# A change to a kernel

A Trainium2 kernel in raw Bass. Each change is traced through the code before it is run; then its result is given, and at the end why.

## The inputs

From the reference program:

~~~python
kernel_name = 'mk_flamingo_gated_d4_seqx_r4_b9c0dd'
~~~

The reference program's inputs, by name, type and shape:

~~~text
x: float32 [4, 1024, 256]
ctx_768: float32 [4, 77, 192]
mask_BxS2_bk0: bool [4, 77]
g_xattn: float32 [4]
g_ffn: float32 [4]
L0_xattn_ln_x_g: float32 [192]
L0_xattn_ln_x_b: float32 [192]
L0_xattn_ln_l_g: float32 [256]
L0_xattn_ln_l_b: float32 [256]
L0_xattn_qn_g: float32 [64]
L0_xattn_kn_g: float32 [64]
L0_xattn_Wq: float32 [256, 256]
L0_xattn_Wkv: float32 [512, 192]
L0_xattn_Wlkv: float32 [512, 256]
L0_xattn_Wo: float32 [256, 256]
L0_xattn_bo: float32 [256]
L0_ffn_router_w: float32 [256, 8]
L0_ffn_router_b: float32 [8]
L0_ffn_expert_w: float32 [8, 256, 256]
L0_ffn_expert_b: float32 [8, 256]
L1_xattn_Wq: float32 [256, 256]
L1_xattn_bq: float32 [256]
L1_xattn_Wk: float32 [192, 256]
L1_xattn_bk: float32 [256]
L1_xattn_Wv: float32 [192, 256]
L1_xattn_bv: float32 [256]
L1_xattn_Wo: float32 [256, 256]
L1_xattn_bo: float32 [256]
L1_ffn_gate_w: float32 [256, 8]
L1_ffn_w1: float32 [8, 256, 128]
L1_ffn_w2: float32 [8, 128, 256]
L1_ffn_w3: float32 [8, 256, 128]
L2_xattn_Wq: float32 [256, 1024]
L2_xattn_Wkv: float32 [192, 2048]
L2_xattn_Wproj: float32 [1024, 256]
L2_xattn_bproj: float32 [256]
L2_ffn_kernel: float32 [256, 256]
L2_ffn_bias: float32 [256]
L2_ffn_a: float32 [256, 16]
L2_ffn_b: float32 [16, 256]
L3_xattn_Wq: float32 [256, 256]
L3_xattn_bq: float32 [256]
L3_xattn_Wk: float32 [192, 256]
L3_xattn_bk: float32 [256]
L3_xattn_Wv: float32 [192, 256]
L3_xattn_bv: float32 [256]
L3_xattn_W1: float32 [256, 512]
L3_xattn_b1: float32 [512]
L3_xattn_W2: float32 [512, 256]
L3_xattn_b2: float32 [256]
L3_ffn_router_w: float32 [8, 256]
L3_ffn_w1: float32 [8, 256, 1024]
L3_ffn_b1: float32 [8, 1024]
L3_ffn_w2: float32 [8, 1024, 256]
L3_ffn_b2: float32 [8, 256]
~~~

## The kernel

This version passes the check below. Parts that the changes do not touch are left out, as marked.

~~~python
from contextlib import ExitStack, contextmanager
import concourse.bass as bass
from concourse import mybir
F32 = mybir.dt.float32
BF16 = mybir.dt.bfloat16
U8 = mybir.dt.uint8
U32 = mybir.dt.uint32
ALU = mybir.AluOpType
ACT = mybir.ActivationFunctionType
AX = mybir.AxisListType
P = 128
B, S, D = 4, 1024, 256
T = S // P
DK = D // P
BLK = 512
NB = S // BLK
TB = BLK // P
M = 77
# ... lines 19 to 21 left out
H0, DH0 = 4, 64
H1, DH1 = 16, 16
H2, DH2 = 16, 64
G = DK
HG = H1 // G
GM = HG * M
CH = [(c * P, min(P, GM - c * P)) for c in range((GM + P - 1) // P)]
# ... lines 29 to 44 left out
def flamingo_kernel(nc, a, out, upto=8):
    ctx = ExitStack()
    with ctx:
        named = []
        def sb(name, shape, dt=F32, stack=ctx):
            named.append(name)
            name = name if stack is ctx else f"{name}_{len(named)}"
            return stack.enter_context(nc.sbuf_tensor(name, shape, dt))
        def sem(name):
            return ctx.enter_context(nc.semaphore(name))
        psum = ctx.enter_context(nc.psum_tensor("psum", [P, 8 * 512], F32))
        def bank(i, n=512):
            return psum[:, 512 * i:512 * i + n]
# ... lines 58 to 64 left out
        def stage(name, count):
# ... lines 66 to 70 left out
                def _(sp):
                    sp.sem_clear(range(old[0].num, old[-1].num + 1))
# ... lines 73 to 76 left out
        ident = sb("ident", [P, P])
        ones_bf = sb("ones_bf", [1, P], BF16)
        ones_f = sb("ones_f", [P, P])
        upper = sb("upper", [P, P])
        cols = sb("cols", list(a["cols"].shape))
        rows = sb("rows", list(a["rows"].shape))
        tg = sb("tg", [P, 8])
        neg_half = sb("neg_half", [P, 16])
        rank = sb("rank", [P, T, E])
# ... lines 86 to 92 stand in the diff
        slot = sb("slot", [P, B * T], U32)
        prob = sb("prob", [P, B * T])
        taken = sb("taken", [P, E])
        x = sb("x", [P, T, D])
        xn = sb("xn", [P, T, D])
        xT = sb("xT", [P, DK, S])
        ctxT = sb("ctxT", [P, 2, M])
        cnT = sb("cnT", [P, 2, M])
        ctx_rep = sb("ctx_rep", [P, 2, GM])
        zeros = xn
        arena = ExitStack()
        ctx.enter_context(arena)
        def wsb(name, shape):
            return arena.enter_context(nc.sbuf_tensor(name, shape, F32))
        w0_qkv = wsb("w0_qkv", [P, DK, 3 * D])
        w0_ckv = wsb("w0_ckv", [P, 2, 2 * D])
# ... lines 109 to 131 left out
        def col(name, k=0):
            return cols[:, COLS[name] + k:COLS[name] + k + 1]
        def row(name):
            return rows[:, ROWS[name] * D:(ROWS[name] + 1) * D]
        def load(eng, group, *pairs):
            loads[group] = (sem("load_" + group), 16 * len(pairs))
            for dst, src in pairs:
                eng.dma_start(dst, src).then_inc(loads[group][0], 16)
# ... lines 140 to 146 left out
        with stage("prepare", 9) as (block, (zeroed, selected, tanhed, maxed, absmax, scaled,
                                              rounded, gates, cleared)):
            quant_tmp = ExitStack()
# ... lines 150 to 152 left out
            def _(sp):
# ... lines 154 to 156 left out
                load(sp, "w0", *chunked(w0_qkv, a["w0_qkv"]), *chunked(w0_ckv, a["w0_ckv"]),
# ... lines 158 to 174 left out
                sp.wait_ge(cleared, 1)
# ... lines 176 to 180 left out
            def _(pool):
                n = [0]
                def fill(ap, value):
                    pool.memset(ap, value).then_inc(zeroed, 1)
                    n[0] += 1
                fill(ident[:, :], 0.0)
                fill(upper[:, :], 1.0)
# ... lines 188 to 194 stand in the diff
                fill(neg_half[:, :], -0.5)
                fill(taken[:, :], 0.0)
                fill(ctxT[:, :, :], 1.0)
                for e in range(E):
                    fill(rank[:, :, e:e + 1], float(E - e))
                pool.wait_ge(zeroed, n[0])
                def choose(ap, op, value, base, pattern, mult):
                    pool.affine_select(out=ap, in_=ap, compare_op=op, fill=value, base=base, pattern=pattern,
                                       channel_multiplier=mult).then_inc(selected, 1)
                choose(ident[:, :], ALU.not_equal, 1.0, 0, [[-1, P]], 1)
                choose(upper[:, :], ALU.is_ge, 0.0, 0, [[1, P]], -1)
                choose(head_of_feature[:, :], ALU.is_ge, 0.0, 0, [[-DH1, HG]], 1)
# ... lines 207 to 215 stand in the diff
                pool.partition_all_reduce(kscale[:, 1:2], kscale[:, 0:1], P,
                                          bass.bass_isa.ReduceOp.max).then_inc(absmax, 1)
            @block.scalar
            def _(act):
                loaded(act, "cols")
                act.activation(tg[:, :], cols[:, COLS["gates"]:COLS["gates"] + 8], ACT.Tanh).then_inc(tanhed, 1)
            @block.vector
            def _(dve):
                dve.memset(zeros[:, :, :], 0.0).then_inc(cleared, 1)
                loaded(dve, "rows")
                dve.wait_ge(tanhed, 1)
                for name, g in GATED:
                    dve.tensor_scalar(row(name), row(name), tg[:, g:g + 1], None, ALU.mult).then_inc(gates, 1)
                loaded(dve, "kern")
                dve.tensor_reduce(kscale[:, 0:1], kern[:, :, :], AX.XY, ALU.max,
                                  apply_absolute_value=True).then_inc(maxed, 1)
                dve.wait_ge(absmax, 1)
                dve.tensor_scalar(kscale[:, 2:3], kscale[:, 1:2], 1.0 / 7.0, None, ALU.mult).then_inc(scaled, 1)
                dve.wait_ge(scaled, 1)
                dve.reciprocal(kscale[:, 3:4], kscale[:, 2:3]).then_inc(scaled, 1)
                dve.wait_ge(scaled, 2)
                dve.tensor_scalar(wq8[:, :, :], kern[:, :, :], kscale[:, 3:4], None, ALU.mult).then_inc(scaled, 1)
# ... lines 238 to 245 left out
                dve.tensor_scalar(wq8[:, :, :], wq8[:, :, :], kscale[:, 2:3], None, ALU.mult).then_inc(rounded, 1)
            quant_tmp.close()
        def tiles_of(c):
            return range(c * TB, (c + 1) * TB)
        def tok(t):
            return slice(t * P, (t + 1) * P)
        def blk(c):
            return slice(c * BLK, (c + 1) * BLK)
        def norm_stage(name, bias_row=None, double=False):
            with stage(name, 10) as (block, (stated, varied, added, powed, normed, turned, evac,
                                             biased, s2, s3)), ExitStack() as tmp:
# ... lines 257 to 261 left out
                def _(dve):
                    for r in range(rounds):
                        src = x if r == 0 else xn
                        if r:
                            dve.wait_ge(normed, T * r)
                        for t in range(T):
                            dve.bn_stats(st[:, t, :], src[:, t, :]).then_inc(stated, 1)
# ... lines 269 to 271 left out
                        dve.wait_ge(powed, r + 1)
                        for t in range(T):
                            dve.tensor_scalar(xn[:, t, :], src[:, t, :], mv[:, t, 0:1], rs[:, 1, t:t + 1],
                                              ALU.subtract, ALU.mult).then_inc(normed, 1)
                @block.gpsimd
                def _(pool):
                    for r in range(rounds):
# ... lines 279 to 281 left out
                        pool.tensor_tensor(rs[:, 1, :], rs[:, 0, :], neg_half[:, 0:T], ALU.pow).then_inc(powed, 1)
# ... lines 283 to 288 left out
                def _(pe):
                    for c in range(NB):
                        for t in tiles_of(c):
                            pe.wait_ge(normed, T * (rounds - 1) + t + 1)
                            for k in range(DK):
                                pe.transpose(bank(DK * c + k)[:, tok(t % TB)], xn[:, t, tok(k)],
                                             ident[:, :]).then_inc(turned, 1)
                @block.scalar
                def _(act):
                    for c in range(NB):
                        act.wait_ge(turned, DK * TB * (c + 1))
                        for k in range(DK):
                            if double:
                                act.activation(xT[:, k, blk(c)], bank(DK * c + k), ACT.Identity,
                                               bias=col("ln_l_b", k), scale=col("ln_l_g", k)).then_inc(evac, 1)
                            else:
                                act.activation(xT[:, k, blk(c)], bank(DK * c + k), ACT.Copy).then_inc(evac, 1)
        def project_stage(name, o_tok, w, group, chunks, gate, c0=0, count=T):
            with stage(name, 4) as (block, (turned, evac, summed, updated)), ExitStack() as tmp:
# ... lines 308 to 310 left out
                def _(pe):
                    loaded(pe, group)
                    def turn_tile(t):
                        if t >= 2:
                            pe.wait_ge(evac, per * (t - 1))
                        for k in range(chunks):
                            pe.transpose(bank(per * (t % 2) + k // 4)[:, tok(k % 4)], o_tok[:, t, tok(k)],
                                         ident[:, :]).then_inc(turned, 1)
# ... lines 319 to 341 left out
                def _(dve):
                    for t in range(count):
                        dve.wait_ge(summed, t + 1)
                        dve.scalar_tensor_tensor(out=x[:, c0 + t, :], in0=bank(6 + t % 2, D), scalar=tg[:, gate:gate + 1],
                                                 in1=x[:, c0 + t, :], op0=ALU.mult, op1=ALU.add).then_inc(updated, 1)
        def load_stage(b):
            with stage("load", 11) as (block, (xs, cs, ms, stated, added, powed, normed, masked, turned,
# ... lines 349 to 367 left out
                def _(dve):
# ... lines 369 to 372 left out
                    dve.wait_ge(powed, 1)
                    dve.tensor_scalar(c_nrm[:, :], c_tok[:, :], mv[:, 0:1], rs[:, 1:2], ALU.subtract,
                                      ALU.mult).then_inc(normed, 1)
                    dve.wait_ge(ms, 32)
                    dve.tensor_scalar(mask_col[:, :], col_u8[:, :], 1.0, LOW, ALU.subtract,
                                      ALU.mult).then_inc(masked, 1)
                    dve.tensor_scalar(mask_row[:, :], row_u8[:, :], 1.0, LOW, ALU.subtract,
                                      ALU.mult).then_inc(masked, 1)
                    dve.wait_ge(evac, 2)
                    dve.tensor_copy(ctx_rep[:, 0, :].rearrange("p (h m) -> p h m", m=M),
                                    ctxT[:, 0, :].unsqueeze(1).to_broadcast([P, HG, M])).then_inc(rep, 1)
                    dve.tensor_copy(ctx_rep[0:C1 + 1, 1, :].rearrange("p (h m) -> p h m", m=M),
                                    ctxT[0:C1 + 1, 1, :].unsqueeze(1).to_broadcast([C1 + 1, HG, M])
                                    ).then_inc(rep, 1)
                @block.gpsimd
                def _(pool):
                    pool.wait_ge(stated, 2)
                    pool.tensor_scalar(rs[:, 0:1], mv[:, 1:2], EPS, None, ALU.add).then_inc(added, 1)
                    pool.wait_ge(added, 1)
                    pool.tensor_tensor(rs[:, 1:2], rs[:, 0:1], neg_half[0:M, 0:1], ALU.pow).then_inc(powed, 1)
                @block.tensor
                def _(pe):
                    pe.wait_ge(cs, 16)
                    pe.transpose(bank(0, M), c_tok[:, 0:P], ident[0:M, 0:M])
                    pe.transpose(bank(1, M)[0:C1, :], c_tok[:, P:C], ident[0:M, 0:M]).then_inc(turned, 1)
                    pe.wait_ge(normed, 1)
                    pe.transpose(bank(2, M), c_nrm[:, 0:P], ident[0:M, 0:M])
                    pe.transpose(bank(3, M)[0:C1, :], c_nrm[:, P:C], ident[0:M, 0:M]).then_inc(turned, 1)
                @block.scalar
                def _(act):
                    act.wait_ge(turned, 1)
                    act.activation(ctxT[:, 0, :], bank(0, M), ACT.Copy).then_inc(evac, 1)
                    act.activation(ctxT[0:C1, 1, :], bank(1, M)[0:C1, :], ACT.Copy).then_inc(evac, 1)
                    act.wait_ge(turned, 2)
                    act.activation(cnT[:, 0, :], bank(2, M), ACT.Identity, bias=col("ln_x_b", 0),
                                   scale=col("ln_x_g", 0)).then_inc(evac, 1)
                    act.activation(cnT[0:C1, 1, :], bank(3, M)[0:C1, :], ACT.Identity,
                                   bias=col("ln_x_b", 1)[0:C1, :], scale=col("ln_x_g", 1)[0:C1, :]).then_inc(evac, 1)
        NK0 = T + 1
        KEYS0 = S + M
# ... lines 413 to 425 stand in the diff
                    def turn_tile(j):
# ... lines 427 to 447 stand in the diff
                                mm = pe.matmul(bank(2 + j % 2, D), xT[:, k, tok(j)], w0_qkv[:, k, 2 * D:3 * D],
                                               start=(k == 0), stop=(k == DK - 1))
# ... lines 450 to 495 stand in the diff
                        h = 0 if j < T else H0
# ... lines 497 to 511 stand in the diff
                        pool.wait_ge(summed, j + 1)
                        pool.tensor_scalar(fl[0:n, j, h:], ss[0:n, j, h:], 1.0 / DH0, 1e-16, ALU.mult,
                                           ALU.max).then_inc(floored, 1)
# ... lines 515 to 542 stand in the diff
                                           start=True, stop=(w == 512))
# ... lines 544 to 639 stand in the diff
            chain(dve.tensor_reduce(best, value, AX.X, ALU.max))
            chain(dve.tensor_tensor(onehot, value, over(best), ALU.is_equal))
            chain(dve.tensor_tensor(onehot, onehot, rank[:, :, :], ALU.mult))
            chain(dve.tensor_reduce(order, onehot, AX.X, ALU.max))
            chain(dve.tensor_tensor(onehot, onehot, over(order), ALU.is_equal))
        def over(v):
            return v.unsqueeze(2).to_broadcast([P, T, E])
# ... lines 647 to 654 left out
        def moe0_stage():
            with stage("moe0", 10) as (block, (logged, centred, exped, step, weighted, turned, wt_ready,
                                               mm_done, added, bias_done)), ExitStack() as tmp:
# ... lines 658 to 663 left out
                PAIRS = E // 2
                NBK = 5
                @block.tensor
                def _(pe):
                    loaded(pe, "e0")
                    for t in range(T):
                        for k in range(DK):
                            mm = pe.matmul(bank(6)[:, E * t:E * (t + 1)], xT[:, k, tok(t)], r0[:, k, :],
                                           start=(k == 0), stop=(k == DK - 1))
                    mm.then_inc(logged, 1)
                    for t in range(T):
                        for p in range(PAIRS):
# ... lines 676 to 678 left out
                            for k in range(DK):
                                mm = pe.matmul(bank(n % NBK), xT[:, k, tok(t)], e0[:, k, 512 * p:512 * (p + 1)],
                                               start=(k == 0), stop=(k == DK - 1))
                            mm.then_inc(mm_done, 1)
                        if t == 0:
# ... lines 684 to 687 left out
                            mm.then_inc(turned, 1)
# ... lines 689 to 695 left out
                def _(act):
                    act.wait_ge(centred, 1)
                    act.activation(ex[:, :, :], lg[:, :, :], ACT.Exp).then_inc(exped, 1)
                    act.wait_ge(turned, 1)
# ... lines 700 to 734 left out
        def moe1_stage():
            with stage("moe1", 12) as (block, (logged, centred, exped, step, weighted, up_done, silued, gated_h,
# ... lines 737 to 746 left out
                PAIRS = E // 2
                N = T * PAIRS
# ... lines 749 to 788 left out
                def _(act):
# ... lines 790 to 792 left out
                    def evacuate(n):
                        act.wait_ge(turned, n + 1)
                        if n >= 2:
                            act.wait_ge(down, n - 1)
                        act.activation(gT[:, n % 2, :, :], bank(3 + n % 2, D).rearrange("p (i q) -> p i q", q=P),
                                       ACT.Copy).then_inc(evac, 1)
                    for n in range(N + 2):
                        if n < N:
# ... lines 801 to 804 left out
                            for i in range(2):
                                e = 2 * p + i
                                act.activation(sl[:, n % 2, i, :], bank(n % 3)[:, i * D:i * D + P], ACT.Silu,
                                               scale=wt[:, t, e:e + 1]).then_inc(silued, 1)
# ... lines 809 to 849 left out
        def small_prepare_stage(name, group, wq, wk, wv, bq, qT, qTb, kbd, kbdb, vbig):
            with stage(name, 7) as (block, (q_done, q_evac, k_done, k_evac, v_done, v_evac, ones_done)), \
# ... lines 852 to 876 left out
                def _(act):
                    for i in range(G * NB):
                        g, c = divmod(i, NB)
                        act.wait_ge(q_done, i + 1)
                        act.activation(qT[:, g, blk(c)], bank(i % 2), ACT.Identity,
                                       bias=col(bq, g)).then_inc(q_evac, 1)
# ... lines 883 to 904 left out
                def _(pool):
                    for g in range(G):
                        pool.tensor_copy(vbig[:, :, g, DH1::DH1 + 1], head_of_row[:, :, :])
                    for i in range(G * NB):
                        g, c = divmod(i, NB)
                        pool.wait_ge(q_evac, i + 1)
                        pool.tensor_copy(qTb[:, g, blk(c)], qT[:, g, blk(c)])
        def small_shift_stage(name, qTb, kbdb, shift, clip):
            with stage(name, 5) as (block, (scored, maxed, capped, turned, shifted)), ExitStack() as tmp:
                mx = sb("mx", [P, T, H1], stack=tmp)
# ... lines 915 to 948 left out
                def _(act):
                    for c in range(NB):
                        act.wait_ge(turned, c + 1)
                        act.activation(shift[:, blk(c)], bank(6 + c)[0:H1, :], ACT.Copy,
                                       scale=-1.0).then_inc(shifted, 1)
        def small_attend_stage(name, qT, kbd, vbig, shift, o_tok):
            with stage(name, 5) as (block, (sdone, edone, pv, recd, ok)), ExitStack() as tmp:
                NPT = 4
                pt = sb("pt", [P, NPT, BLK], stack=tmp)
                rc = sb("rc", [P, 2, TB, HG], stack=tmp)
# ... lines 959 to 1022 left out
                pt = sb("pt", [P, NPT, BLK], stack=tmp)
                rc = sb("rc", [P, 2, TB, HG], stack=tmp)
# ... lines 1025 to 1122 left out
                def _(act):
                    act.wait_ge(k_done, 1)
                    for i in range(2):
                        act.activation(kT[:, 4 * i:4 * i + 4, :], bank(i, 4 * M).rearrange("p (j m) -> p j m", m=M),
                                       ACT.Copy).then_inc(k_evac, 1)
                @block.vector
                def _(dve):
                    dve.memset(v_aug[:, :, DH2:DH2 + 1], 1.0)
                    for i in range(2):
                        dve.wait_ge(v_done, i + 1)
                        dve.tensor_copy(v_aug[:, 8 * i:8 * i + 8, 0:DH2],
                                        bank(2 + i)[0:M, :].rearrange("p (h d) -> p h d", d=DH2)).then_inc(v_evac, 1)
                @block.gpsimd
                def _(pool):
                    pool.wait_ge(k_evac, 2)
                    pool.tensor_copy(kTb[:, :, :], kT[:, :, :])
        def attend2_stage(c, qT, qTb, kT, kTb, v_aug, o_tok):
            with stage("attend2", 12) as (block, (q_done, q_evac, q_bf, scored, maxed, turned, shifted, sdone,
                                                  edone, pv, recd, ok)), ExitStack() as tmp:
                mx = sb("mx", [P, TB, H2], stack=tmp)
                shift = sb("shift", [H2, BLK], BF16, stack=tmp)
                NPT = 2
                pt = sb("pt", [M, NPT, BLK], stack=tmp)
                rc = sb("rc", [P, 2, TB], stack=tmp)
                HB = 4
                def head(h):
                    return slice(DH2 * (h % 2), DH2 * (h % 2) + DH2), h // 2
# ... lines 1150 to 1152 left out
                def _(pe):
# ... lines 1154 to 1184 left out
                    def values(h):
# ... lines 1186 to 1198 left out
                def _(act):
# ... lines 1200 to 1202 left out
                    for h in range(H2):
# ... lines 1204 to 1206 left out
                        act.activation(pt[:, h % NPT, :], bank(6 + h % 2)[0:M, :], ACT.Exp,
                                       scale=float(DH2) ** -0.5).then_inc(edone, 1)
# ... lines 1209 to 1250 left out
                def _(act):
                    for c in range(NB):
                        act.wait_ge(a_done, c + 1)
                        act.activation(lowT[:, c, :], bank(c)[0:16, :], ACT.Copy).then_inc(a_evac, 1)
                @block.vector
                def _(dve):
                    for t in range(T):
                        dve.wait_ge(summed, t + 1)
                        dve.scalar_tensor_tensor(out=x[:, t, :], in0=bank(2 + t % 4, D), scalar=tg[:, 6:7],
                                                 in1=x[:, t, :], op0=ALU.mult, op1=ALU.add).then_inc(updated, 1)
# ... lines 1261 to 1306 left out
                def _(dve):
                    for t in range(T):
                        dve.wait_ge(summed, t + 1)
                        dve.scalar_tensor_tensor(out=x[:, t, :], in0=bank(6 + t % 2, D), scalar=tg[:, 3:4],
                                                 in1=x[:, t, :], op0=ALU.mult, op1=ALU.add).then_inc(updated, 1)
# ... lines 1312 to 1317 left out
                before = sb("before", [P, T + 1, E], stack=tmp)
# ... lines 1319 to 1322 left out
                def _(sp):
                    sp.dma_start(residual.rearrange("(b t p) d -> b p t d", p=P, t=T)[bass.ds(b, 1)]
                                 .rearrange("o p t d -> p (o t) d"), x[:, :, :]).then_inc(saved, 16)
                    sp.wait_ge(saved, 16)
# ... lines 1327 to 1339 left out
                def _(act):
                    act.wait_ge(centred, 1)
                    act.activation(ex[:, :, :], lg[:, :, :], ACT.Exp).then_inc(exped, 1)
# ... lines 1343 to 1380 left out
                def _(pool):
                    pool.wait_ge(placed, 1)
                    for t in range(T):
                        pool.indirect_dma_start(out=slots_in, out_offset=bass.IndirectOffsetOnAxis(
                            ap=to[:, t:t + 1], axis=0), in_=xn[:, t, :], in_offset=None,
                            bounds_check=SLOTS - 1, oob_is_err=False).then_inc(sent, 16)
                    pool.wait_ge(sent, b * (16 * T) + 16 * T)
        def expert_stage(e, bufs, mine, nxt):
            w1, w2, b1, b2, tk = bufs[mine]
            with stage("expert", 8) as (block, (loading, turned, evac, up_done, gelued, down, biased, stored)), \
# ... lines 1391 to 1435 left out
                def _(act):
                    for n in range(2 * FC):
                        half, f = divmod(n, FC)
                        act.wait_ge(up_done, n + 1)
                        act.activation(hT[:, f, half * HALF:(half + 1) * HALF], bank(4 + n % 2, HALF), ACT.Gelu,
                                       bias=b1[:, f:f + 1]).then_inc(gelued, 1)
                @block.vector
                def _(dve):
                    for i in range(2 * DK):
                        half, k = divmod(i, DK)
                        dve.wait_ge(turned, i + 1)
                        dve.tensor_copy(tT[:, k, half * HALF:(half + 1) * HALF], bank(i, HALF)).then_inc(evac, 1)
# ... lines 1448 to 1450 left out
        def expert_loads(sp, e, buf, loading):
# ... lines 1452 to 1459 left out
            sp.dma_start(b2[:, :], of(a["L3_ffn_b2"]).to_broadcast([P, D])).then_inc(loading, 16)
        def combine_stage(b):
            with stage("combine", 4) as (block, (xs, indexed, summed, stored)), ExitStack() as tmp:
# ... lines 1463 to 1467 left out
                def _(sp):
                    sp.dma_start(x[:, :, :], residual.rearrange(of_batch, p=P, t=T)[bass.ds(b, 1)]
                                 .rearrange("o p t d -> p (o t) d")).then_inc(xs, 16)
                    sp.wait_ge(summed, T)
# ... lines 1472 to 1475 left out
                def _(dve):
# ... lines 1477 to 1480 left out
                    for t in range(T):
                        dve.wait_ge(fetched[t], b * 16 + 16)
                        dve.scalar_tensor_tensor(out=x[:, t, :], in0=got[:, t, :], scalar=pr[:, t:t + 1],
                                                 in1=x[:, t, :], op0=ALU.mult, op1=ALU.add).then_inc(summed, 1)
                @block.gpsimd
                def _(pool):
                    pool.wait_ge(indexed, 1)
                    for t in range(T):
                        pool.indirect_dma_start(out=got[:, t, :], out_offset=None, in_=slots_out,
                                                in_offset=bass.IndirectOffsetOnAxis(ap=idx[:, t:t + 1], axis=0),
                                                bounds_check=SLOTS - 1, oob_is_err=True).then_inc(fetched[t], 16)
        def small_buffers(stack):
            return (sb("qT1", [P, G, S], stack=stack), sb("qTb1", [P, G, S], BF16, stack=stack),
                    sb("kbd", [P, G, GM], stack=stack), sb("kbdb", [P, G, GM], BF16, stack=stack),
                    sb("vbig", [P, len(CH), G, VW], stack=stack), sb("shift1", [H1, S], BF16, stack=stack))
        with nc.Fori(0, B) as b:
            at_start = turn[0]
            load_stage(b)
# ... lines 1499 to 1505 stand in the diff
                qkv0_stage(qT, kT, qTb, kTb, v_aug)
                attend0_stage(qT, kT, qTb, kTb, v_aug, xn)
            project_stage("project0", xn, w0_o, "w0", DK, 0)
            if upto > 1:
                norm_stage("norm1")
                moe0_stage()
            if upto > 2:
                norm_stage("norm2", bias_row="bo1")
                with ExitStack() as tmp:
# ... lines 1515 to 1522 left out
            if upto > 4:
                norm_stage("norm4", bias_row="bproj")
                with ExitStack() as tmp:
                    kT = sb("kT2", [P, KC2, M], stack=tmp)
                    kTb = sb("kTb2", [P, KC2, M], BF16, stack=tmp)
                    v_aug = sb("v2", [M, H2, DH2 + 1], stack=tmp)
                    qT = sb("qT2", [P, KC2, BLK], stack=tmp)
                    o_tok = sb("o2", [P, TB, H2 * DH2], stack=tmp)
                    kv2_stage(kT, kTb, v_aug)
                    for c in range(NB):
                        with ExitStack() as tmp2:
                            qTb = sb("qTb2", [P, KC2, BLK], BF16, stack=tmp2)
                            attend2_stage(c, qT, qTb, kT, kTb, v_aug, o_tok)
# ... lines 1536 to 1539 left out
            if upto > 6:
                norm_stage("norm6", bias_row="b2_3")
                with ExitStack() as tmp:
# ... lines 1543 to 1553 left out
                    def _(sp):
                        sp.dma_start(out.rearrange("(b t p) d -> b p t d", p=P, t=T)[bass.ds(b, 1)]
                                     .rearrange("o p t d -> p (o t) d"), x[:, :, :]).then_inc(dumped, 16)
                        sp.wait_ge(dumped, 16)
                        for group in loads:
                            loaded(sp, group)
# ... lines 1560 to 1570 left out
                    def _(sp):
                        expert_loads(sp, 0, bufs[0], loading)
                        sp.wait_ge(loading, 16 * 5)
# ... lines 1574 to 1623 left out
~~~

## The check

Each version is built for the chip and then run in the instruction-level simulator with its race detector on. The run must end, and the outputs must be finite and agree with the reference within bounds. A version can fail by a data race, a semaphore race, a deadlock, NaN or inf, wrong values, a read of memory that it has not written, or a refusal by the build. The simulator fills memory that was never written with NaN and refuses most reads of bytes that still belong to an earlier tile.

## Change 1, to the kernel above

~~~diff
--- before.py
+++ after.py
@@ -86,7 +86,6 @@
         head_of_feature = sb("head_of_feature", [P, HG])
         head_of_row = sb("head_of_row", [P, len(CH), HG])
         pick_row = sb("pick_row", [H1, G, GM], BF16)
-        pick0 = sb("pick0", [H0, H0, P], BF16)
         pick2 = sb("pick2", [H2, H2, M], BF16)
         mask_col = sb("mask_col", [M, 1])
         mask_row = sb("mask_row", [1, M], BF16)
@@ -188,7 +187,6 @@
                 fill(head_of_feature[:, :], 1.0)
                 fill(head_of_row[:, :, :], 1.0)
                 fill(pick_row[:, :, :], 0.0)
-                fill(pick0[:, :, :], 0.0)
                 fill(pick2[:, :, :], 0.0)
                 fill(ones_bf[:, :], 1.0)
                 fill(ones_f[:, :], 1.0)
@@ -207,9 +205,8 @@
                 choose(head_of_row[:, :, :], ALU.is_ge, 0.0, 0, [[P, len(CH)], [-M, HG]], 1)
                 choose(pick_row[:, :, :].rearrange("p g (h m) -> p g h m", m=M), ALU.not_equal, 1.0, 0,
                        [[-HG, G], [-1, HG], [0, M]], 1)
-                choose(pick0[:, :, :], ALU.not_equal, 1.0, 0, [[-1, H0], [0, P]], 1)
                 choose(pick2[:, :, :], ALU.not_equal, 1.0, 0, [[-1, H2], [0, M]], 1)
-                pool.wait_ge(selected, 7)
+                pool.wait_ge(selected, 6)
                 choose(head_of_feature[:, :], ALU.is_ge, 0.0, DH1 - 1, [[DH1, HG]], -1)
                 choose(head_of_row[:, :, :], ALU.is_ge, 0.0, M - 1, [[-P, len(CH)], [M, HG]], -1)
                 pool.wait_ge(maxed, 1)
@@ -413,13 +410,16 @@
         def key_rows(j):
             return P if j < T else M
         def qkv0_stage(qT, kT, qTb, kTb, v_aug):
-            with stage("qkv0", 10) as (block, (qk_done, v_done, squared, summed, floored, powed, normed, turned,
-                                               evac, v_evac)), ExitStack() as tmp:
+            with stage("qkv0", 12) as (block, (qk_done, v_done, squared, summed, floored, powed, normed, turned,
+                                               evac, bf_evac, v_evac, cleared)), ExitStack() as tmp:
                 sq = sb("sq", [P, 2, 2 * D], stack=tmp)
                 ss = sb("ss", [P, NK0, 2 * H0], stack=tmp)
                 fl = sb("fl", [P, NK0, 2 * H0], stack=tmp)
                 ri = sb("ri", [P, NK0, 2 * H0], stack=tmp)
                 qk = sb("qk", [P, 2, 2 * D], stack=tmp)
+                QB = 3
+                def qk_bank(j):
+                    return bank((0, 1, 6)[j % QB])
                 @block.tensor
                 def _(pe):
                     loaded(pe, "w0")
@@ -427,21 +427,22 @@
                         n = key_rows(j)
                         pe.wait_ge(normed, j + 1)
                         if j >= 2:
-                            pe.wait_ge(evac, 2 * (j - 1))
+                            pe.wait_ge(evac, j - 1)
+                            pe.wait_ge(bf_evac, j - 1)
                         first = 0 if j < T else DK
                         for i in range(first, 2 * DK):
                             mm = pe.transpose(bank(4 + j % 2)[:, i * P:i * P + n], qk[0:n, j % 2, tok(i)],
                                               ident[0:n, 0:n])
                         mm.then_inc(turned, 1)
                     for j in range(NK0):
-                        n = key_rows(j)
+                        if j >= QB:
+                            pe.wait_ge(normed, j - QB + 1)
+                            pe.wait_ge(squared, j - QB + 1)
                         if j >= 2:
-                            pe.wait_ge(normed, j - 1)
-                            pe.wait_ge(squared, j - 1)
                             pe.wait_ge(v_evac, j - 1)
                         if j < T:
                             for k in range(DK):
-                                mm = pe.matmul(bank(j % 2), xT[:, k, tok(j)], w0_qkv[:, k, 0:2 * D],
+                                mm = pe.matmul(qk_bank(j), xT[:, k, tok(j)], w0_qkv[:, k, 0:2 * D],
                                                start=(k == 0), stop=(k == DK - 1))
                             mm.then_inc(qk_done, 1)
                             for k in range(DK):
@@ -450,46 +451,66 @@
                             mm.then_inc(v_done, 1)
                         else:
                             for k, r in enumerate((P, C1)):
-                                mm = pe.matmul(bank(j % 2)[0:M, D:2 * D], cnT[0:r, k, :], w0_ckv[0:r, k, 0:D],
+                                mm = pe.matmul(qk_bank(j)[0:M, D:2 * D], cnT[0:r, k, :], w0_ckv[0:r, k, 0:D],
                                                start=(k == 0), stop=(k == 1))
                             mm.then_inc(qk_done, 1)
                             for k, r in enumerate((P, C1)):
                                 mm = pe.matmul(bank(2 + j % 2)[0:M, 0:D], cnT[0:r, k, :], w0_ckv[0:r, k, D:2 * D],
                                                start=(k == 0), stop=(k == 1))
                             mm.then_inc(v_done, 1)
-                        if j:
-                            turn_tile(j - 1)
+                        if j >= 2:
+                            turn_tile(j - 2)
+                    turn_tile(NK0 - 2)
                     turn_tile(NK0 - 1)
                 @block.scalar
                 def _(act):
                     def evacuate(j):
                         act.wait_ge(turned, j + 1)
                         n = key_rows(j)
-                        for i in range(2 * DK):
-                            src = bank(4 + j % 2)[:, i * P:i * P + n]
-                            if i < DK and j < T:
-                                act.activation(qT[:, i, tok(j)], src, ACT.Identity,
-                                               scale=col("qn_g"), bias=0.0)
-                            elif i >= DK:
-                                mm = act.activation(kT[:, i - DK, j * P:j * P + n], src, ACT.Identity,
-                                                    scale=col("kn_g"), bias=0.0)
-                                mm.then_inc(evac, 1)
+                        both = bank(4 + j % 2).rearrange("p (i q) -> p i q", q=P)[:, :, 0:n]
+                        if j < T:
+                            act.activation(qT[:, :, tok(j)], both[:, 0:DK, :], ACT.Identity,
+                                           scale=col("qn_g"), bias=0.0)
+                        for i in range(2):
+                            r = slice(DH0 * i, DH0 * (i + 1))
+                            op = act.activation(kT[r, i::2, j * P:j * P + n], both[r, DK:2 * DK, :], ACT.Identity,
+                                                scale=col("kn_g")[r, :], bias=0.0)
+                        op.then_inc(evac, 1)
                     for j in range(NK0):
                         n = key_rows(j)
                         lo = 0 if j < T else D
                         act.wait_ge(qk_done, j + 1)
                         if j >= 2:
                             act.wait_ge(summed, j - 1)
-                        act.activation(sq[0:n, j % 2, lo:], bank(j % 2)[0:n, lo:], ACT.Square).then_inc(squared, 1)
+                        act.activation(sq[0:n, j % 2, lo:], qk_bank(j)[0:n, lo:], ACT.Square).then_inc(squared, 1)
                         act.wait_ge(v_done, j + 1)
                         act.activation(v_aug[0:n, j, :, 0:DH0],
                                        bank(2 + j % 2, D)[0:n, :].rearrange("p (h d) -> p h d", d=DH0),
                                        ACT.Copy).then_inc(v_evac, 1)
-                        if j:
-                            evacuate(j - 1)
+                        if j >= 2:
+                            evacuate(j - 2)
+                    evacuate(NK0 - 2)
                     evacuate(NK0 - 1)
                 @block.vector
                 def _(dve):
+                    def scale_tile(j):
+                        n = key_rows(j)
+                        h = 0 if j < T else H0
+                        dve.wait_ge(powed, j + 1)
+                        if j >= 2:
+                            dve.wait_ge(turned, j - 1)
+                        dve.tensor_tensor(qk[0:n, j % 2, h * DH0:].rearrange("p (h d) -> p h d", d=DH0),
+                                          qk_bank(j)[0:n, h * DH0:].rearrange("p (h d) -> p h d", d=DH0),
+                                          ri[0:n, j, h:].unsqueeze(2).to_broadcast([n, 2 * H0 - h, DH0]),
+                                          ALU.mult).then_inc(normed, 1)
+                    def bf_tile(j):
+                        n = key_rows(j)
+                        dve.wait_ge(turned, j + 1)
+                        both = bank(4 + j % 2).rearrange("p (i q) -> p i q", q=P)[:, :, 0:n]
+                        if j < T:
+                            dve.tensor_scalar(qTb[:, :, tok(j)], both[:, 0:DK, :], col("qn_g"), None, ALU.mult)
+                        dve.tensor_scalar(kTb[:, :, j * P:j * P + n], both[:, DK:2 * DK, :], col("kn_g"), None,
+                                          ALU.mult).then_inc(bf_evac, 1)
                     dve.memset(v_aug[:, :, :, DH0:DH0 + 1], 1.0)
                     for j in range(NK0):
                         n = key_rows(j)
@@ -497,15 +518,18 @@
                         dve.wait_ge(squared, j + 1)
                         dve.tensor_reduce(ss[0:n, j, h:], sq[0:n, j % 2, h * DH0:].rearrange("p (h d) -> p h d", d=DH0),
                                           AX.X, ALU.add).then_inc(summed, 1)
-                        dve.wait_ge(powed, j + 1)
-                        if j >= 2:
-                            dve.wait_ge(turned, j - 1)
-                        dve.tensor_tensor(qk[0:n, j % 2, h * DH0:].rearrange("p (h d) -> p h d", d=DH0),
-                                          bank(j % 2)[0:n, h * DH0:].rearrange("p (h d) -> p h d", d=DH0),
-                                          ri[0:n, j, h:].unsqueeze(2).to_broadcast([n, 2 * H0 - h, DH0]),
-                                          ALU.mult).then_inc(normed, 1)
+                        if j:
+                            scale_tile(j - 1)
+                        if j >= 3:
+                            bf_tile(j - 3)
+                    scale_tile(NK0 - 1)
+                    for j in range(NK0 - 3, NK0):
+                        bf_tile(j)
                 @block.gpsimd
                 def _(pool):
+                    for i in range(2):
+                        pool.memset(kT[DH0 * (1 - i):DH0 * (2 - i), i::2, :], 0.0).then_inc(cleared, 1)
+                    pool.wait_ge(cleared, 2)
                     for j in range(NK0):
                         n = key_rows(j)
                         h = 0 if j < T else H0
@@ -515,28 +539,28 @@
                         pool.wait_ge(floored, j + 1)
                         pool.tensor_tensor(ri[0:n, j, h:], fl[0:n, j, h:], neg_half[0:n, h:2 * H0],
                                            ALU.pow).then_inc(powed, 1)
-                    pool.wait_ge(evac, 2 * NK0)
-                    for k in range(DK):
-                        pool.tensor_copy(qTb[:, k, :], qT[:, k, :])
-                        pool.tensor_copy(kTb[:, k, 0:KEYS0], kT[:, k, 0:KEYS0])
         def attend0_stage(qT, kT, qTb, kTb, v_aug, o_tok):
             with stage("attend0", 9) as (block, (scored, maxed, turned, shifted, sdone, edone, pv, ok,
                                                  recd)), ExitStack() as tmp:
-                mx = sb("mx", [P, T, H0], stack=tmp)
-                shift = sb("shift", [H0, NB, BLK], BF16, stack=tmp)
+                mx = sb("mx", [P, 2, TB], stack=tmp)
+                shift = sb("shift", [1, 2, BLK], BF16, stack=tmp)
                 NPT = 4
                 pt = sb("pt", [P, NPT, BLK], stack=tmp)
                 rc = sb("rc", [P, 2, TB], stack=tmp)
-                def head(h):
-                    return slice(DH0 * (h % 2), DH0 * (h % 2) + DH0), h // 2
-                N = H0 * NK0
+                UNITS = H0 * NB
+                R = NK0 + 1
+                def unit(u):
+                    return divmod(u, NB)
+                def ring(u, j):
+                    return bank(3 + (u * R + j + 1) % 3)
                 @block.tensor
                 def _(pe):
-                    def score_max(t, h):
-                        r, k = head(h)
-                        n = H0 * t + h
-                        if n:
-                            pe.wait_ge(maxed, n)
+                    def score_max(u, q):
+                        h, c = unit(u)
+                        t = c * TB + q
+                        r, k = slice(DH0 * (h % 2), DH0 * (h % 2 + 1)), h // 2
+                        if u * TB + q:
+                            pe.wait_ge(maxed, u * TB + q)
                         for lo in range(0, KEYS0, 512):
                             w = min(512, KEYS0 - lo)
                             mm = pe.matmul(psum[:, lo:lo + w], qTb[r, k, tok(t)], kTb[r, k, lo:lo + w],
@@ -544,96 +568,91 @@
                         mm = pe.matmul(psum[:, S:S + M], ones_bf[0:1, :], mask_row[0:1, :],
                                        start=False, stop=True)
                         mm.then_inc(scored, 1)
-                    def turn_max(c):
-                        pe.wait_ge(maxed, H0 * TB * (c + 1))
-                        for t in tiles_of(c):
-                            mm = pe.transpose(bank(3, BLK)[0:H0, tok(t % TB)], mx[:, t, :], ident[:, :])
+                    def bank_free(u, j):
+                        turn_ = u * R + j + 1 - 3
+                        if turn_ < 0:
+                            return
+                        v, i = divmod(turn_, R)
+                        if i == 0:
+                            pe.wait_ge(shifted, v + 1)
+                        else:
+                            pe.wait_ge(edone, v * NK0 + i)
+                    def turn_max(u):
+                        pe.wait_ge(maxed, TB * (u + 1))
+                        bank_free(u, -1)
+                        for q in range(TB):
+                            mm = pe.transpose(ring(u, -1)[0:1, tok(q)], mx[:, u % 2, q:q + 1], ident[:, :])
                         mm.then_inc(turned, 1)
-                    def scores(c, i):
-                        h, j = divmod(i, NK0)
-                        r, k = head(h)
-                        n = c * N + i
+                    def scores(u, j):
+                        h, c = unit(u)
                         w = key_rows(j)
-                        if i == 0:
-                            pe.wait_ge(shifted, c + 1)
-                        if n >= 3:
-                            pe.wait_ge(edone, n - 2)
-                        pe.matmul(bank(3 + n % 3)[0:w, :], kT[r, k, j * P:j * P + w], qT[r, k, blk(c)],
+                        if j == 0:
+                            pe.wait_ge(shifted, u + 1)
+                        bank_free(u, j)
+                        pe.matmul(ring(u, j)[0:w, :], kT[:, h, j * P:j * P + w], qT[:, h // 2, blk(c)],
                                   start=True, stop=False)
-                        pe.matmul(bank(3 + n % 3)[0:w, :], pick0[:, h, 0:w], shift[:, c, :],
+                        pe.matmul(ring(u, j)[0:w, :], ones_bf[0:1, 0:w], shift[:, u % 2, :],
                                   start=False, stop=True).then_inc(sdone, 1)
-                    def values(c, i):
-                        h, j = divmod(i, NK0)
-                        n = c * N + i
+                    def values(u, j):
+                        h = unit(u)[0]
+                        n = u * NK0 + j
                         w = key_rows(j)
                         pe.wait_ge(edone, n + 1)
-                        g = c * H0 + h
-                        if j == 0 and g >= 2:
-                            pe.wait_ge(ok, g - 1)
+                        if j == 0 and u >= 2:
+                            pe.wait_ge(ok, u - 1)
                         for q in range(TB):
-                            mm = pe.matmul(bank(6 + g % 2)[:, q * (DH0 + 1):(q + 1) * (DH0 + 1)],
+                            mm = pe.matmul(bank(6 + u % 2)[:, q * (DH0 + 1):(q + 1) * (DH0 + 1)],
                                            pt[0:w, n % NPT, tok(q)], v_aug[0:w, j, h, :],
                                            start=(j == 0 and q == 0), stop=(j == NK0 - 1), skip_group_check=True)
                         mm.then_inc(pv, 1)
-                    for t in tiles_of(0):
-                        for h in range(H0):
-                            score_max(t, h)
+                    for q in range(TB):
+                        score_max(0, q)
                     turn_max(0)
-                    ahead = [(t, h) for t in tiles_of(1) for h in range(H0)]
-                    for c in range(NB):
-                        for i in range(N + 2):
-                            if i < N:
-                                scores(c, i)
-                            if i >= 2:
-                                values(c, i - 2)
-                            if c == 0 and i % 2 == 0 and ahead:
-                                score_max(*ahead.pop(0))
-                        if c == 0:
-                            pe.wait_ge(edone, N)
-                            turn_max(1)
+                    for n in range(UNITS * NK0 + 2):
+                        u, j = divmod(n, NK0)
+                        if u < UNITS:
+                            scores(u, j)
+                        if n >= 2:
+                            values(*divmod(n - 2, NK0))
+                        if u + 1 < UNITS and j % 2 == 1:
+                            score_max(u + 1, j // 2)
+                        if u + 1 < UNITS and j == NK0 - 1:
+                            turn_max(u + 1)
                 @block.scalar
                 def _(act):
-                    for c in range(NB):
-                        for i in range(N):
-                            h, j = divmod(i, NK0)
-                            n = c * N + i
-                            w = key_rows(j)
-                            act.wait_ge(sdone, n + 1)
-                            if n >= NPT:
-                                act.wait_ge(pv, n - NPT + 1)
-                            act.activation(pt[0:w, n % NPT, :], bank(3 + n % 3)[0:w, :], ACT.Exp,
-                                           scale=float(DH0) ** -0.5,
-                                           bias=(mask_col[:, 0:1] if j == T else 0.0)).then_inc(edone, 1)
-                @block.vector
-                def _(dve):
-                    def largest(t, h):
-                        dve.wait_ge(scored, H0 * t + h + 1)
-                        dve.tensor_reduce(mx[:, t, h:h + 1], psum[:, 0:KEYS0], AX.X, ALU.max).then_inc(maxed, 1)
-                    def shift_rows(c):
-                        dve.wait_ge(turned, c + 1)
-                        dve.tensor_scalar(shift[:, c, :], bank(3)[0:H0, :], -1.0, None, ALU.mult).then_inc(shifted, 1)
-                    def outputs(c, h):
-                        g = c * H0 + h
-                        dve.wait_ge(pv, NK0 * (g + 1))
-                        o = bank(6 + g % 2, TB * (DH0 + 1)).rearrange("p (q d) -> p q d", d=DH0 + 1)
-                        dve.reciprocal(rc[:, g % 2, :].unsqueeze(2), o[:, :, DH0:DH0 + 1]).then_inc(recd, 1)
-                        dve.wait_ge(recd, g + 1)
+                    for n in range(UNITS * NK0):
+                        u, j = divmod(n, NK0)
+                        w = key_rows(j)
+                        act.wait_ge(sdone, n + 1)
+                        if n >= NPT:
+                            act.wait_ge(pv, n - NPT + 1)
+                        act.activation(pt[0:w, n % NPT, :], ring(u, j)[0:w, :], ACT.Exp,
+                                       scale=float(DH0) ** -0.5,
+                                       bias=(mask_col[:, 0:1] if j == T else 0.0)).then_inc(edone, 1)
+                @block.vector
+                def _(dve):
+                    def find_shift(u):
+                        for q in range(TB):
+                            dve.wait_ge(scored, u * TB + q + 1)
+                            dve.tensor_reduce(mx[:, u % 2, q:q + 1], psum[:, 0:KEYS0], AX.X,
+                                              ALU.max).then_inc(maxed, 1)
+                        dve.wait_ge(turned, u + 1)
+                        dve.tensor_scalar(shift[:, u % 2, :], ring(u, -1)[0:1, :], -1.0, None,
+                                          ALU.mult).then_inc(shifted, 1)
+                    def outputs(u):
+                        h, c = unit(u)
+                        dve.wait_ge(pv, NK0 * (u + 1))
+                        o = bank(6 + u % 2, TB * (DH0 + 1)).rearrange("p (q d) -> p q d", d=DH0 + 1)
+                        dve.reciprocal(rc[:, u % 2, :].unsqueeze(2), o[:, :, DH0:DH0 + 1]).then_inc(recd, 1)
+                        dve.wait_ge(recd, u + 1)
                         dve.tensor_tensor(o_tok[:, c * TB:(c + 1) * TB, h * DH0:(h + 1) * DH0], o[:, :, 0:DH0],
-                                          rc[:, g % 2, :].unsqueeze(2).to_broadcast([P, TB, DH0]),
+                                          rc[:, u % 2, :].unsqueeze(2).to_broadcast([P, TB, DH0]),
                                           ALU.mult).then_inc(ok, 1)
-                    for t in tiles_of(0):
-                        for h in range(H0):
-                            largest(t, h)
-                    shift_rows(0)
-                    ahead = [(t, h) for t in tiles_of(1) for h in range(H0)]
-                    for h in range(H0):
-                        for _ in range(5 if ahead else 0):
-                            if ahead:
-                                largest(*ahead.pop(0))
-                        outputs(0, h)
-                    shift_rows(1)
-                    for h in range(H0):
-                        outputs(1, h)
+                    find_shift(0)
+                    for u in range(UNITS):
+                        if u + 1 < UNITS:
+                            find_shift(u + 1)
+                        outputs(u)
         def first_largest(chain, dve, value, onehot, best, order):
             def over(v):
                 return v.unsqueeze(2).to_broadcast([P, T, E])
@@ -1499,7 +1518,7 @@
             norm_stage("norm0", bias_row="bo0", double=True)
             with ExitStack() as tmp:
                 qT = sb("qT0", [P, DK, S], stack=tmp)
-                kT = sb("kT0", [P, DK, KEYS0 + 3], stack=tmp)
+                kT = sb("kT0", [P, H0, KEYS0 + 3], stack=tmp)
                 qTb = sb("qTb0", [P, DK, S], BF16, stack=tmp)
                 kTb = sb("kTb0", [P, DK, KEYS0 + 3], BF16, stack=tmp)
                 v_aug = sb("v0", [P, NK0, H0, DH0 + 1], stack=tmp)
~~~

### Trace

1. Hunks in order.
 - `pick0` loses its tensor, fill and `choose`; `selected` waits for 6.
 - `qkv0` takes 12 semaphores, adding `bf_evac` and `cleared`. The qk banks become 0, 1, 6.
 - PE turns tile j-2, where it turned j-1.
 - ACT evacuates with wider patterns into `kT` per head.
 - DVE gains `scale_tile` and `bf_tile`.
 - Pool clears half of `kT` and drops the bf16 copies.
 - `attend0` is rebuilt over 8 units (h, c), with ring banks 3 to 5 and one-row shifts.
 - `kT0` becomes [P, 4, 1104].

2. Constants: T=8, DK=2, NK0=9, KEYS0=1101, TB=4, NB=2, UNITS=8, R=10. The `choose` calls before the wait are ident, upper, head_of_feature, head_of_row, pick_row and pick2. That is six, matching `pool.wait_ge(selected, 6)`. Fills are counted by `n[0]`. No printed line still reads `pick0`.

3. Does `kT0` fit? It grows by 2·1104·4 = 8832 bytes. Attend0 tensors: qT 8192, kT 17664, qTb 4096, kTb 4416, v 9·4·65·4 = 9360, pt 8192, shift 2048, mx and rc 64, giving 54032. Attend2 in the passing kernel, with KC2 = 1024/128 = 8: kT 2464, kTb 1232, v 4160, qT 16384, o 16384, qTb 8192, mx 256, shift 1024, pt 4096, rc 32, giving 54224. The permanent tensors shrink by 1024. The new peak is below one that already fits, as far as the printed allocations show.

4. `qkv0` names: qk_done, v_done, squared, summed, floored, powed, normed, turned, evac, bf_evac, v_evac, cleared are 12, and moe1 and attend2 also ask for 12.

5. qk bank reuse. At j=3 PE writes bank 0 again after `normed` ≥ 1 and `squared` ≥ 1, so tile 0 has been squared and scaled. At j=8 it writes bank 6, last used by tile 5, after both counts reach 6. The v bank waits `v_evac` ≥ j-1, which is tile j-2. These hold.

6. Progress. At PE j=2, `turn_tile(0)` needs `normed` ≥ 1. DVE issues `scale_tile(0)` at its j=1, after `squared` ≥ 2, which PE j=1 feeds. At PE j=5, `turn_tile(3)` needs `normed` 4, `evac` 2 and `bf_evac` 2. `bf_tile(1)` is in DVE j=4, and `evacuate(1)` in ACT j=3. At the end, `turn_tile(8)` needs `evac` 7 and `bf_evac` 7. `bf_tile(6)` follows `scale_tile(8)`, which waits `turned` ≥ 7, already given by `turn_tile(6)` in PE j=8. `turn_tile(7)` needs `bf_evac` 6, and `bf_tile(5)` is in DVE j=8. No cycle.

7. qk slots: `scale_tile(j)` writes slot j%2 after `turned` ≥ j-1, so tile j-2 has been read. The sq slots wait `summed` ≥ j-1. Both are closed.

8. Layout of `kT`: for i=0, partitions 0–63 of heads 0 and 2 come from both[0:64, 2:4]. For i=1, partitions 64–127 of heads 1 and 3. Pool clears `kT[DH0 * (1 - i):DH0 * (2 - i), i::2, :]`: partitions 64–127 of heads 0, 2 and 0–63 of heads 1, 3. That is the exact complement, so it neither races with ACT nor leaves NaN. For tile 8, transposes i=2, 3 write columns 256 and 384 for 77, the columns `both` reads. The ACT scale pointer is sliced on the same partitions.

9. bf16 copies: DVE writes `qTb[:, :, tok(j)]` and `kTb[:, :, j * P:j * P + n]` with the same gains. All 1101 columns are covered. There is one PSUM input and an SBUF output, which is legal.

10. Do `evacuate(j)` and `bf_tile(j)` read bank 4+j%2 together? The Trainium skill's PSUM page counts ScalarE-read with VectorE-read on one bank and quadrant as a collision. For j ≤ 5, `bf_tile(j)` sits in DVE iteration j+3 behind `squared` ≥ j+4. Square(j+3) comes after `evacuate(j)` on ACT, whose queue is strict FIFO, so they are ordered. For j=6, 7, 8 the loop is over: `bf_tile(7)` waits only for `turned` ≥ 8, as `evacuate(7)` does. Those reads can overlap. No bytes change, so it is not an ordinary read/write race; whether the detector reports two reads in one bank is not shown by any printed line. This stays open.

11. Bank writes against those reads: `turn_tile(8)` writes bank 4 after both counts reach 7, covering tile 6. PE is safe from both readers.

12. Attend0 ring. Position p = 10u+j+1, bank 3+p%3, predecessor p-3. For scores(0,2), p-3=0 gives `shifted` ≥ 1. For turn_max(1), p-3=7 gives (0,7), `edone` ≥ 7, which is exp of j=6. For scores(1,0), 8 gives `edone` ≥ 8. For scores(1,2), 10 gives (1,0), `shifted` ≥ 2. For scores(7,8), 76 gives (7,6), `edone` ≥ 69, key tile 5. The counts are right.

13. Max path: `score_max` writes banks 0–2 after `maxed` ≥ 4u+q. The 77 columns at 1024 are started with stop false and closed by the mask matmul. At unit u, j=1,3,5,7 run q=0..3 for u+1, and j=8 turns them. `mx[:, u % 2]` is rewritten only after DVE has waited for the turn of u-2. Shift slot u%2 is rewritten after `turned` ≥ u+1, whose transpose follows scores(u-2,·) and scores(u-1,·) on PE; the skill states that matmuls complete in program order.

14. Deadlock test in the middle. PE n=10 does values(0,8), giving `pv` 9, before score_max(2,0). DVE outputs(0) then runs, then find_shift(2). PE n=12 waits `maxed` ≥ 9, which DVE gives from `scored` 9. PE n=20 runs values(2,0), waiting `ok` ≥ 1, already given. At n=72 and 73, u=8, so only values(7,7) and values(7,8) run. ACT waits `pv` ≥ n-3, and values trails scores by two. It ends.

15. Values of the new score: kT[:, h] against qT[:, h//2] contracts 128 rows, 64 of them zero times finite qT, so the head's dot product is exact. The shift matmul is `ones_bf[0:1, 0:w]` by `shift[:, u % 2, :]`, both bf16 at partition 0, K=1. The row holds -max for tiles c·4..c·4+3, matching blk(c), and softmax cancels its bf16 rounding. Operand shapes are legal.

16. Outputs: bank 6+u%2 is reused after `ok` ≥ u-1. The first matmul of a unit has start set only for q=0, clearing the bank's bits, so the other q overwrite. o_tok takes tiles c·4.. and columns h·64, all eight blocks.

17. Weighing: counts, addresses, slots and values all close. The riskiest new access in attend0 is PE rewriting ring banks, closed by `bank_free`. The remaining doubt is the shared PSUM reads of tiles 6 to 8, which could be reported as a bank conflict. The forecast is a pass, with B as the alternative.

Verdict before the run: it passes the check (chance of passing: 75 in 100).

### Result

The version failed with a data race.

~~~text
PsumBankConflict: PSUM bank conflict (core 0): DVE READ(psum) and the earlier Activation READ(psum) both use PSUM bank 4, partitions 0-31, and nothing orders them: the earlier instruction is Activation instruction #47 and engine DVE is only synchronized with Activation instructions through #44.
Prior Instruction I-620 : ACT Activation out=[dt.float32@kT0_41_set+768:[[4416, 64], [2208, 2], [1, 128]]] in=[dt.float32@psum_set+2304:[[4096, 64], [1, 256]], 0, dt.float32@cols_set+25:[[34, 64], [1, 1]], 0] func=ActivationFunctionType.Identity 
Current Instruction I-694 : DVE TensorScalarPtr wait:S[stage_1_7]>=7 out=[dt.bfloat16@qTb0_42_set+768:[[2048, 128], [1024, 2], [1, 128]]] in=[dt.float32@psum_set+2048:[[4096, 128], [1, 256]], dt.float32@cols_set+24:[[34, 128], [1, 1]]] op0=AluOpType.mult reverse0=False op1=AluOpType.bypass reverse1=False apply_transpose=False is_tensor_scalar_addr=False is_scalar_tensor_tensor=False is_tensor_tensor_scan=False negate_second_output=False 
~~~

## Trying a fix

Step 10 already found this: the message's two reads of PSUM bank 4 are `evacuate(6)`'s `kT` write (+768, second half) on ACT and `bf_tile(6)`'s `qTb` write on DVE, which waits only for `turned` ≥ 7. `bf_tile(j)` needs ACT's completion count, `evac` ≥ j+1.

~~~diff
--- before.py
+++ after.py
@@ -507,4 +507,5 @@
                         n = key_rows(j)
                         dve.wait_ge(turned, j + 1)
+                        dve.wait_ge(evac, j + 1)
                         both = bank(4 + j % 2).rearrange("p (i q) -> p i q", q=P)[:, :, 0:n]
                         if j < T:
~~~

`evac` rises once per tile, on the last ACT read, so every DVE read of tile j follows ACT's reads; `turn_tile(j + 2)` still waits for both readers. The new wait could deadlock, but `evacuate(6)`, `evacuate(7)` and `evacuate(8)` need only `turned`, whose transposes need `bf_evac` of tiles two back. No semaphore or space is added. The remaining risk is a fault in the rebuilt `attend0` that this stop hid; its ring and counts recount cleanly. Chance of passing: 88 in 100.

The patched version passed the check.

The run confirms that `evac` ≥ j+1 closes the conflict and that nothing later in the check fails; the patched version was not run on a chip. The patch cures the fault, keeps the whole change and leaves `turned` redundant in `bf_tile`. The cause's "second half" is loose: psum+2304 is the bank's K half, read by the `i = 0` activation on partitions 0-63, and kT0+768 is the start of tile 6 in head 0. The forecast's "need only `turned`" is false: `evacuate(6)` also queues behind Square(8), which waits for `summed` ≥ 7.

## Why change 1 failed

The deciding rule is on the Trainium skill's PSUM page: two engines that use one bank and quadrant at once collide, reads against reads included. Before the change only ACT read banks 4 and 5 in `qkv0`, and Pool copied `qTb` and `kTb` from SBUF after `evac`, so no second reader existed.

On a chip, overlapping reads raise `PSUM_COLLISION` and mostly return wrong data. Whether they overlap here is not run.

The trace in hindsight. Step 10 found the exact pair and then left it open: "whether the detector reports two reads in one bank is not shown by any printed line". It had just cited the PSUM page, which counts ScalarE-read against VectorE-read as a collision, and the check runs with a race detector and lists a data race among its failures. "No bytes change" is no defence, since that rule goes by bank and quadrant rather than by bytes. Two waits on the same `turned` value, with no edge between the readers, were enough to settle it.

Step 17 then weighed this as a remaining doubt and forecast a pass. It should have ranked first, because no wait orders the pair. Step 11 only covers PE against the two readers.

Step 3 left out the `qkv0` peak: 43728 + 4096 + 4096 + 864 = 52784 bytes, still below 54224. The deciding counts in steps 5, 6, 12 and 14 hold.

To carry over. When a change makes ScalarE and VectorE both read the same quadrant of a PSUM bank, look for a wait, direct or through a chain of other waits, that orders the two readers for every tile. Include the loop's tail, where the loop's own waits may no longer order them. Treat unordered reads there as a conflict.
